# A change to a kernel

A Trainium2 kernel in raw Bass. Each change is traced through the code before it is run; then its result is given, and at the end why.

## The inputs

From the reference program:

~~~python
kernel_name = 'mk_vit_tower_cls_d1_tok_img256_r4_bac19c'
~~~

The reference program's inputs, by name, type and shape:

~~~text
x: float32 [8, 64, 128, 64]
cls_tok: float32 [1, 1, 64]
L0_tok_W: float32 [64, 1152]
L0_attn_WQ: float32 [64, 64]
L0_attn_WK: float32 [64, 64]
L0_attn_WV: float32 [64, 64]
L0_ffn_Wr: float32 [64, 8]
L0_ffn_br: float32 [8]
L0_ffn_W1: float32 [8, 64, 64]
L0_ffn_b1: float32 [8, 64]
L0_ffn_g1: float32 [8, 64]
L0_ffn_be1: float32 [8, 64]
L0_ffn_m1: float32 [8, 64]
L0_ffn_v1: float32 [8, 64]
L0_ffn_W2: float32 [8, 64, 64]
L0_ffn_b2: float32 [8, 64]
L0_ffn_g2: float32 [8, 64]
L0_ffn_be2: float32 [8, 64]
L0_ffn_m2: float32 [8, 64]
L0_ffn_v2: float32 [8, 64]
L0_ffn_Wo: float32 [8, 64, 64]
L0_ffn_bo: float32 [8, 64]
~~~

## The kernel

This version passes the check below. Parts that the changes do not touch are left out, as marked.

~~~python
from contextlib import ExitStack
import numpy as np
import concourse.bass as bass
from concourse import mybir
F32 = mybir.dt.float32
F32R = mybir.dt.float32r
ALU = mybir.AluOpType
ACT = mybir.ActivationFunctionType
AX = mybir.AxisListType.X
NB, C, T, V = 8, 64, 128, 64
D = 64
NTOK = 16
# ... lines 13 to 15 left out
NT = S // 128
# ... lines 17 to 20 left out
NEXP, NPAIR = 8, 4
CH = 512
QG = 4
# ... lines 24 to 36 left out
def tower(nc, x, cls_tok, tok_W, WQ, WK, WV, Wr, br, W1, b1, g1, be1, m1, v1,
          W2, b2, g2, be2, m2, v2, Wo, bo, ident_in, dft_in, out):
    ctx = ExitStack()
    def sb(name, shape, dt=F32):
        return ctx.enter_context(nc.sbuf_tensor(name, shape, dt))
# ... lines 42 to 45 left out
    with ctx:
# ... lines 47 to 52 left out
        xc = sb("xc", [128, NT, D])
        sq = sb("sq", [128, NT, D])
        e32 = [sb(f"e32_{i}", [128, NT, D]) for i in range(2)]
        gwp = sb("gwp", [128, QG, 2, 64])
        pick = sb("pick", [128, NPAIR, 2, D])
        bo2 = sb("bo2", [64, 2, D])
        xc2 = sb("xc2", [128, NT, D])
        e232 = sb("e232", [128, NT, D])
        facc = sb("facc", [128, 1, CH])
        eT = [sb(f"eT{i}", [128, CH]) for i in range(2)]
# ... lines 63 to 66 left out
        PT = [sb(f"PT{g}", [128, 4 * (g + 1), CH]) for g in range(2)]
        PTd = sb("PTd", [128, NT, CH])
        WB = PTd
        UT = sb("UT", [128, CH])
        U2 = [sb("U0", [128, CH]), UT]
# ... lines 72 to 74 left out
        E2T = sb("E2T", [128, NB, CH])
# ... lines 76 to 78 left out
        ident = sb("ident", [128, 128])
# ... lines 80 to 98 left out
        negc2 = sb("negc2", [128, NEXP])
        WrB = sb("WrB", [128, 2 * NEXP])
# ... lines 101 to 105 left out
        s1, c1 = bn_s[:, 0, :], bn_c[:, 0, :]
# ... lines 107 to 112 left out
        st = sb("st", [128, 4, NT])
        st2 = sb("st2", [128, 4, NT])
        pz = sb("pz", [128, 5, QG])
        pzl = sb("pzl", [128, 5, QG])
        cst = sb("cst", [128, 16])
# ... lines 118 to 123 stand in the diff
        ccx = sb("ccx", [8, D])
        e2c = sb("e2c", [8, D])
        e2cT = sb("e2cT", [64, 8])
        h1c = sb("h1c", [128, NPAIR, 8])
        t2c = sb("t2c", [64, NEXP, 8])
# ... lines 129 to 131 left out
        dgs, s2B = Hs[:, 0:CH], Hs[:, CH:CH + NPAIR * D]
        EPs = EP[:, :, :].rearrange("p a n -> p (a n)")
        Wraw = EPs[:, 2496:2496 + NF * C].rearrange("p (f c) -> p f c", c=C)
        turn = EPs[:, 0:2496].rearrange("p (a d) -> p a d", d=D)
        sumO = xc2[:, 0:5, :]
# ... lines 137 to 142 stand in the diff
              [EPs[:, CH * e:CH * e + CH] for e in range(NEXP)]]
        yT = [UT, Z[:, 0:CH]]
        Sp = [pb(f"Sp{i}", [128, 2 * CH]) for i in range(2)]
        PTB = pb("PTB", [128, 2 * CH])
        PTp = [PTB[:, CH * i:CH * i + CH] for i in range(2)]
        MM = pb("MM", [128, 2 * CH])
        M0, M1 = MM[:, 0:CH], MM[:, CH:2 * CH]
        L1p = [[Sp[i][:, CH * c:CH * c + CH] for c in range(2)] for i in range(2)]
# ... lines 151 to 167 left out
        s_ready, negm_done, exp_done, tri_done, p_done, pt_ready, pt_done = (
            sem(n) for n in "s_ready negm_done exp_done tri_done p_done pt_ready pt_done".split())
        u_ready, u_done, o_ready, p0_arg, p0_exp, p0_done, tot_done, rinv_done = (
# ... lines 171 to 174 left out
        n2_sum, n2_mean, n2_cent, n2_sq, n2_ss, n2_var, n2_rstd = (
            sem(n) for n in "n2_sum n2_mean n2_cent n2_sq n2_ss n2_var n2_rstd".split())
        e2_done, facc_done, e2t_ready, e2t_done = (
            sem(n) for n in "e2_done facc_done e2t_ready e2t_done".split())
        passed_pool, passed_dve, passed_pe = (
            sem(n) for n in "passed_pool passed_dve passed_pe".split())
        l1_ready, h1_done, l2_ready, t_done = (
            sem(n) for n in "l1_ready h1_done l2_ready t_done".split())
        l3_ready, y_done, ysum_done, tr_ready, o_done, hw_done = (
            sem(n) for n in "l3_ready y_done ysum_done tr_ready o_done hw_done".split())
        oc_done = sem("oc_done")
        st_out = [sem(f"st_out{i}") for i in range(2)]
        once = {
            "pool_steps": """const_set const_set const_set const_set ag_z gwp_z bo_z wr_z u0_z pick_made pick_made pick_made c_var c_rstd bn_var bn_m bn_rstd bn_scale bn_ms bn_shift
                bn_c2z bn_diag bn_w2
# ... lines 190 to 202 stand in the diff
            engine, = (steps for steps in once.values() if step in steps)
            return [0, *(place + 1 for place, name in enumerate(engine) if name == step)][max(n, 0)]
        def up_to_last(batches):
            return min(batches, NB) if isinstance(batches, int) else batches
        def at(value):
            return max(value, 0) if isinstance(value, int) else value
        def bc(ap, n):
            return ap.unsqueeze(2).to_broadcast([ap.shape[0], ap.shape[1], n])
        def bct(ap, n):
            return ap.unsqueeze(1).to_broadcast([ap.shape[0], n, ap.shape[1]])
        def Hb(b, t0=0, n=NT):
            return H[:, bass.ds(b, 1), t0 * D:(t0 + n) * D].rearrange("p a (t d) -> p (a t) d", d=D)
        def chunks(t):
            if t < QG:
# ... lines 217 to 224 stand in the diff
            return L2p[p % 2 if NPAIR * b + p >= NPAIR * (NB - 1) - 1 else 0]
        def place(t):
            return 2 * (t % QG) + t // QG
        def tile_of(p, down):
            return NT - 1 - p if down else p
        def chunks_at(p, down):
            if not down:
                return chunks(p)
            t = NT - 1 - p
# ... lines 234 to 240 stand in the diff
        @block.sync
        def _(sp):
            sp.dma_start(ident[:, :], ident_in).then_inc(ld_first, 16)
# ... lines 244 to 293 left out
        def _(pool):
# ... lines 295 to 299 left out
            pool.memset(agT[:, :], 0.0).then_inc(pool_steps, 1)
            pool.memset(gwp[:, :, :, :], 0.0).then_inc(pool_steps, 1)
# ... lines 302 to 308 stand in the diff
            pool.tensor_tensor(turn[:, 22:NANG, :], bct(eye2[:, :], NANG - 22), bc(dft[:, 22:NANG], D), ALU.mult).then_inc(turn_high, 1)
            pool.wait_ge(turn_high, 1)
            pool.tensor_copy(pick[0:64, :, :, :], eye2[0:64, 0:NEXP].rearrange("p (a s) -> p a s", s=2)
                             .unsqueeze(3).to_broadcast([64, NPAIR, 2, D])).then_inc(pool_steps, 1)
            for s in range(2):
                pool.tensor_copy(pick[64:128, :, 1 - s, :], eye2[64:128, NEXP + s:2 * NEXP:2]
                                 .unsqueeze(2).to_broadcast([64, NPAIR, D])).then_inc(pool_steps, 1)
            pool.wait_ge(pool_steps, nth("pick_made", 3))
            pool.wait_ge(dve_steps, nth("c_ss", 1))
            pool.tensor_scalar(st[:, 2, 0:1], st[:, 1, 0:1], 1.0 / D, EPS_LN, ALU.mult, ALU.add).then_inc(pool_steps, 1)
# ... lines 319 to 409 left out
            def last_batch(b):
                tri(b, 2, True)
                tri(b, 3, True)
                add_class(b - 1, 1)
                tri(b, 4, True)
# ... lines 415 to 425 stand in the diff
                pool.wait_ge(pv_done, 2 * b + order + 1)
                hb = Hb(b, QG * g, QG)
                pool.tensor_tensor(hb, hb, pv[:, :, :], ALU.add).then_inc(pvs_done, 1)
            def class_h():
                pool.wait_ge(dve_steps, nth("k_a0", 1))
                pool.tensor_tensor(ccx[:, :], v0B[0:8, :], clsS[:, 6:7].to_broadcast([8, D]), ALU.mult).then_inc(pool_steps, 1)
                pool.wait_ge(pool_steps, nth("k_h1", 1))
                pool.tensor_tensor(h2c[:, :], ccx[:, :], c0B[0:8, :], ALU.add).then_inc(pool_steps, 1)
            def class_rstd():
                pool.wait_ge(dve_steps, nth("k_ss", 1))
                pool.tensor_scalar(clsS[:, 10:11], clsS[:, 9:10], 1.0 / D, EPS_LN, ALU.mult, ALU.add).then_inc(pool_steps, 1)
# ... lines 437 to 468 left out
        def _(act):
            def copy(dst, src):
                return act.activation(dst, src, ACT.Copy)
# ... lines 472 to 517 left out
            def expo(b, q, p, down=False):
                act.wait_ge(negm_done, at(8 * b + p + 1))
                act.wait_ge(p_done, at(8 * b + p - 1))
                t = tile_of(p, down)
                n = 128 * t
                act.activation(EP[:, p % 2, n:n + 128], W4[p % 4][:, n:n + 128], ACT.Exp, bias=negm[q][:, t:t + 1],
                               scale=-1.0).then_inc(exp_done, 1)
                if t > 0:
                    act.activation(EP[:, p % 2, 0:n], W4[p % 4][:, 0:n], ACT.Exp, bias=negm[q][:, t:t + 1],
                                   scale=-1.0).then_inc(left_done, 1)
            def pt_copy(b, p, down=False):
                t = tile_of(p, down)
                for i, k0, n in chunks_at(p, down):
                    act.wait_ge(pt_ready, at(NCH * b + i + 1))
                    g, tq = t // QG, t % QG
                    if t in ((QG - 1,) if down else (0, QG)):
                        act.wait_ge(u_ready, at(2 * (b - 1) + g + 1))
                    copy((PTd if down and g else PT[g])[:, k0:k0 + n, 128 * tq:128 * tq + 128],
                         PTp[i % 2][:, 0:128 * n].rearrange("p (k q) -> p k q", q=128)).then_inc(pt_done, 1)
# ... lines 537 to 548 stand in the diff
            def ln2_sq(b):
                act.wait_ge(n2_cent, at(b + 1))
                act.wait_ge(e2t_ready, at(b))
                act.activation(e232[:, :, :], xc2[:, :, :], ACT.Square).then_inc(n2_sq, 1)
            def e2t_copy(b, bank):
                act.wait_ge(e2t_ready, at(b + 1))
# ... lines 555 to 561 stand in the diff
                               bias=c1[:, p:p + 1], scale=s1[:, p:p + 1]).then_inc(h1_done, 2)
            z_copy(0)
            act.wait_ge(pe_steps, nth("bn_T", 1))
            copy(bn[:, :, :, :], M1[:, 320:360].rearrange("p (n l a) -> p n l a", n=5, l=2)).then_inc(act_steps, 1)
            h_copy(0)
            act.wait_ge(pe_steps, nth("c_e0T", 1))
            copy(e0T[:, :], M1[0:64, 3 * D:3 * D + 128]).then_inc(act_steps, 1)
            ln1_sq(0, 0)
            act.wait_ge(pe_steps, nth("bn_rows", 1))
            copy(s2B, Q0[:, 0:NPAIR * D]).then_inc(act_steps, 1)
# ... lines 572 to 588 left out
            def pairs(b, q, y_next=True):
# ... lines 590 to 605 left out
                pt_copy(b, 4)
                sr_copy(b + 1, 1 - q, M1[:, 0:2 * NT])
# ... lines 608 to 615 stand in the diff
                if y_next:
                    h_copy(b + 2)
                pt_copy(b, 6)
                expo(b + 1, 1 - q, 0, not y_next)
# ... lines 620 to 655 left out
                pairs(2 * j + 2, 0)
# ... lines 657 to 678 stand in the diff
            copy(UT[:, :], M1[:, :]).then_inc(u_done, 1)
            pt_copy(b, 4, True)
# ... lines 681 to 715 stand in the diff
            for i in range(NPAIR):
                act.wait_ge(pe_steps, nth("q_bc", i + 1))
                copy(WB[:, 2 * i:2 * i + 2, :], Sp[i % 2][:, :].rearrange("p (e s) -> p e s", e=2)).then_inc(act_steps, 1)
            def y_copy(b):
                act.wait_ge(l3_ready, at(4 * b + 4))
                act.wait_ge(tr_ready, at(b - 1))
                copy(yT[b % 2][:, :], Q0 if b == NB - 1 else M1).then_inc(y_done, 1)
# ... lines 723 to 728 stand in the diff
                    h1_wide(n)
            y_copy(NB - 1)
        @block.vector
        def _(dve):
            dve.wait_ge(ld_first, 32)
            dve.tensor_tensor(eye2[:, :], ident[:, 0:D], ident[:, D:2 * D], ALU.add).then_inc(eye2_done, 1)
            dve.wait_ge(eye2_done, 1)
            dve.tensor_tensor(turn[:, 0:22, :], bct(eye2[:, :], 22), bc(dft[:, 0:22], D), ALU.mult).then_inc(turn_low, 1)
# ... lines 737 to 784 left out
            def mask(b, q, p, down=False):
                dve.wait_ge(tri_done, at(8 * b + p + 1))
                t = tile_of(p, down)
                if t > 0:
                    dve.wait_ge(left_done, at(7 * b + p + (1 if down else 0)))
                n = 128 * (t + 1)
                dve.scalar_tensor_tensor(out=W4[p % 4][:, 0:n], in0=W4[p % 4][:, 0:n], scalar=0.0, in1=EP[:, p % 2, 0:n],
                                         op0=ALU.not_equal, op1=ALU.mult,
                                         accum_out=rsum[q][:, t:t + 1]).then_inc(p_done, 1)
# ... lines 794 to 814 left out
            def o_norm(b, g):
                dve.wait_ge(o_ready, at(2 * b + g + 1))
                dve.wait_ge(h2_done, at(2 * b + g))
                dve.tensor_tensor(ot[:, :, :], M1[:, 0:QG * D].rearrange("p (t d) -> p t d", d=D), bc(pz[:, 3, :], D),
                                  ALU.mult).then_inc(ot_done, 1)
# ... lines 820 to 830 left out
            def ln2_e(b):
                dve.wait_ge(n2_rstd, at(b + 1))
                dve.tensor_tensor(e2tok, xc2[:, :, :].rearrange("p (c i) d -> p c i d", c=2),
                                  st2[:, 3, :].rearrange("p (c i) -> p c i", c=2).unsqueeze(3).to_broadcast([128, 2, QG, D]),
                                  ALU.mult).then_inc(e2_done, 1)
# ... lines 836 to 840 left out
            def class_max():
                dve.wait_ge(pe_steps, nth("k_r0T", 1))
                dve.tensor_reduce(clsS[:, 0:1], M0[0:8, 0:128], AX, ALU.min).then_inc(dve_steps, 1)
                dve.wait_ge(dve_steps, nth("k_max", 1))
                dve.tensor_scalar(clsS[:, 1:2], w00[0:8, 0:1], -SCALE, clsS[:, 0:1], ALU.mult, ALU.min).then_inc(dve_steps, 1)
                dve.wait_ge(dve_steps, nth("k_max2", 1))
                dve.scalar_tensor_tensor(out=clsS[:, 2:3], in0=w00[0:8, 0:1], scalar=SCALE, in1=clsS[:, 1:2],
                                         op0=ALU.mult, op1=ALU.add).then_inc(dve_steps, 1)
            def class_weight():
                dve.wait_ge(act_steps, nth("k_exp", 1))
                dve.scalar_tensor_tensor(out=clsS[:, 4:5], in0=w00[0:8, 0:1], scalar=0.0, in1=clsS[:, 3:4],
                                         op0=ALU.not_equal, op1=ALU.mult).then_inc(dve_steps, 1)
                dve.wait_ge(dve_steps, nth("k_p0", 1))
                dve.tensor_scalar(clsS[:, 5:6], clsS[:, 4:5], EPS_SUM, None, ALU.add).then_inc(dve_steps, 1)
                dve.wait_ge(dve_steps, nth("k_tot", 1))
                dve.reciprocal(clsS[:, 5:6], clsS[:, 5:6]).then_inc(dve_steps, 1)
                dve.wait_ge(dve_steps, nth("k_rc", 1))
                dve.tensor_tensor(clsS[:, 6:7], clsS[:, 4:5], clsS[:, 5:6], ALU.mult).then_inc(dve_steps, 1)
            def class_centre():
                dve.wait_ge(pool_steps, nth("k_h2", 1))
                dve.reduce_sum(clsS[:, 7:8], h2c[:, :], AX).then_inc(dve_steps, 1)
                dve.wait_ge(dve_steps, nth("k_sum", 1))
                dve.tensor_scalar(clsS[:, 8:9], clsS[:, 7:8], -1.0 / D, None, ALU.mult).then_inc(dve_steps, 1)
                dve.wait_ge(dve_steps, nth("k_mean", 1))
                dve.tensor_scalar(ccx[:, :], h2c[:, :], clsS[:, 8:9], None, ALU.add).then_inc(dve_steps, 1)
# ... lines 866 to 945 left out
            def last_ss(name, half):
                dve.wait_ge(act_steps, nth("t_sq" + name, 1))
                dve.reduce_sum(st[:, 1, half], sq[:, half, :], AX).then_inc(dve_steps, 1)
            def last_add(t, pz_, o):
                dve.scalar_tensor_tensor(out=H[:, b, D * t:D * t + D], in0=o, scalar=pz_[:, 3, t % QG:t % QG + 1],
                                         in1=H[:, b, D * t:D * t + D], op0=ALU.mult, op1=ALU.add,
                                         accum_out=st[:, 0, t:t + 1]).then_inc(dve_steps, 1)
            def last_e(c, half):
                dve.wait_ge(pool_steps, nth("t_rstd" + "BA"[c], 1))
                return dve.tensor_tensor(eltok[:, c, :, :], xc[:, half, :], bc(st[:, 3, half], D), ALU.mult)
            A, B = slice(QG, NT), slice(0, QG)
            class_arg(b - 1, 0, 1)
            smax(b, 1, 2, True)
            smax(b, 1, 3, True)
# ... lines 960 to 1029 stand in the diff
            dve.reciprocal(gs9[:, 2, :], gs9[:, 1, :]).then_inc(dve_steps, 1)
            dve.wait_ge(dve_steps, nth("q_rc", 1))
            for r in range(2):
                dve.tensor_tensor(gwp[:, :, r, 0:2 * NEXP].rearrange("p i (c e) -> p i c e", c=2),
                                  gl9[:, 0:NT, :].rearrange("p (i c) e -> p i c e", c=2),
# ... lines 1035 to 1042 stand in the diff
                    dve.wait_ge(l2_ready, at(8 * b + e + 1))
                    dve.wait_ge(l3_ready, at(4 * (b - 1) + p - 3))
                    dve.scalar_tensor_tensor(out=t2[b % 2][e], in0=l2_bank(b, p)[s], scalar=negc2[:, e:e + 1], in1=WB[:, e, :],
                                             op0=ALU.max, op1=ALU.mult).then_inc(t_done, 1)
            def y_sum(b):
                dve.wait_ge(y_done, at(b + 1))
                dve.tensor_tensor(yT[b % 2][:, :], yP[b // (NB - 1)][0], yT[b % 2][:, :], ALU.add).then_inc(ysum_done, 1)
# ... lines 1050 to 1078 left out
        def _(pe):
            ON = dict(start=True, stop=True)
# ... lines 1081 to 1181 left out
            def score(b, q, p, down=False):
# ... lines 1183 to 1192 left out
            def p_turn(b, p, late=0, paired=False, down=False):
                for i, k0, n in chunks_at(p, down):
# ... lines 1195 to 1210 left out
                    for k in range(n):
                        ins = pe.transpose(PTp[i % 2][:, 128 * k:128 * k + 128],
# ... lines 1213 to 1223 stand in the diff
                nk = QG * (g + 1)
                hi = nk if hi is None else hi
                if paired:
                    pe.wait_ge(pt_done, at(NCH * b + (NCH if g else QG)))
# ... lines 1228 to 1230 left out
                elif lo == 0:
                    pe.wait_ge(pt_done, at(NCH * b + (NCH if g else QG)))
                    pe.wait_ge(ot_done, at(2 * b + g))
                    if g == 0:
# ... lines 1235 to 1242 stand in the diff
                                    start=(k < 2), stop=(k >= nk - 2), skip_group_check=True)
# ... lines 1244 to 1250 stand in the diff
            def e2_turn(b, bank, paired=False, e2=e232):
                pe.wait_ge(e2_done, at(b + 1))
                if paired:
                    pe.wait_ge(negm_done, at(8 * (b + 2) + 1))
                for i in range(QG):
                    ins = pe.transpose(bank[:, 128 * i:128 * i + 128], e2[:, 2 * i:2 * i + 2, :], ident[:, :])
                ins.then_inc(e2t_ready, 1)
# ... lines 1258 to 1314 left out
            def layer1(n, free=None):
                b, p = n // NPAIR, n % NPAIR
                pe.wait_ge(e2t_done, b + 1)
# ... lines 1318 to 1328 stand in the diff
                        ins = pe.matmul(l1_bank(n)[64 * s:64 * s + 64, CH * c:CH * c + CH],
                                        W1f[rows, 128 * p + 64 * s:128 * p + 64 * s + 64], E2T[rows, b, :], **ON)
                ins.then_inc(l1_ready, 2)
# ... lines 1332 to 1354 left out
            def pairs(b, q, y_next=True, y_more=True):
# ... lines 1356 to 1381 left out
                p_turn(b, 5, paired=True)
                if y_next:
                    y_piece(b + 2, q, 6)
# ... lines 1385 to 1398 stand in the diff
                if not y_next:
                    pe.wait_ge(dve_steps, nth("bn_bo", 2))
                e2_turn(b - 1, Sp[0] if y_next else M0, paired=y_next)
# ... lines 1402 to 1406 left out
                if y_next:
                    pe.wait_ge(e2t_done, at(b))
# ... lines 1409 to 1417 left out
            def layer2(b, p):
                if b == 0 and p == 0:
                    pe.wait_ge(dve_steps, nth("c_m", 2))
                elif b == 0 and p == 1:
                    pe.wait_ge(dve_steps, nth("q_wbc", 1))
                elif b == 0 and p == 2:
                    pe.wait_ge(t_done, 2)
                else:
# ... lines 1426 to 1432 stand in the diff
                        half = 64 * (1 - s if c else s)
                        ins = pe.matmul(l2_bank(b, p)[c][half:half + 64, :], W2f[rows, p, :], h1[b % 4][rows, c, p, :], **ON)
                        if s == 1:
                            ins.then_inc(l2_ready, 1)
            def layer3(b, j):
                if j == 0 and b == 0:
                    pe.wait_ge(oc_done, 1)
                    pe.wait_ge(dve_steps, nth("q_wbc", 1))
# ... lines 1441 to 1457 left out
            def turn_out(b):
# ... lines 1459 to 1462 left out
                for i in range(QG):
                    ins = pe.transpose(yP[b // (NB - 1)][0][:, 128 * i:128 * i + 128], yT[b % 2][:, 128 * i:128 * i + 128], ident[:, :])
# ... lines 1465 to 1471 stand in the diff
                    rows = slice(64 * r, 64 * r + 64)
                    ins = pe.matmul(L1p[i % 2][r], pick[rows, i, :, :], wT[rows, :], **ON)
                ins.then_inc(pe_steps, 1)
            score(b, 1, 2, True)
# ... lines 1476 to 1493 stand in the diff
            for k in range(NT):
                q0 = 128 * max(0, k - QG)
                top = D if k % 4 in (1, 2) else 0
# ... lines 1497 to 1518 stand in the diff
            for i in range(1, QG):
                ins = pe.matmul(M0[:, D * i:D * i + D], U2[0][:, 128 * i:128 * i + 128], WVT[:, :], **ON)
# ... lines 1521 to 1550 stand in the diff
                for s in range(2):
# ... lines 1552 to 1565 stand in the diff
            pe.wait_ge(act_steps, nth("q_wTc", 1))
            for i in range(QG):
# ... lines 1568 to 1573 stand in the diff
            weight_rows(3)
            pe.wait_ge(t_done, 4)
            pe.wait_ge(pool_steps, nth("c_t", 1))
            for e in range(NEXP):
# ... lines 1578 to 1580 left out
            layer2(0, 3)
            pe.wait_ge(act_steps, nth("c_y", 1))
# ... lines 1583 to 1592 stand in the diff
                    layer1(n)
                layer2(b, 2)
                turn_out(b - 1)
                for n in L1_AT[b][1]:
# ... lines 1597 to 1627 left out
~~~

## The check

Each version is built for the chip and then run in the instruction-level simulator with its race detector on. The run must end, and the outputs must be finite and agree with the reference within bounds. A version can fail by a data race, a semaphore race, a deadlock, NaN or inf, wrong values, a read of memory that it has not written, or a refusal by the build. The simulator fills memory that was never written with NaN and refuses most reads of bytes that still belong to an earlier tile.

## Change 1, to the kernel above

~~~diff
--- before.py
+++ after.py
@@ -118,6 +118,7 @@
         gl9 = sb("gl9", [128, 9, NEXP])
         gw9 = sb("gw9", [128, 9, NEXP])
         gs9 = sb("gs9", [128, 3, 9])
+        glx = sb("glx", [128, 2, NT * NEXP])
         f64 = sb("f64", [64, 128])
         clsS = sb("clsS", [8, 16])
         h2c = sb("h2c", [8, D])
@@ -137,6 +138,7 @@
         wT = EPs[:, 0:CH]
         wTc = EPs[0:NEXP, CH:CH + 128]
         e2tok = e232[:, :, :].rearrange("p (i c) d -> p c i d", c=2)
+        XT = eT
         eltok = e32[0][:, :, :].rearrange("p (i c) d -> p c i d", c=2)
         O32 = [xc, xc2]
         t2 = [[(G[e // 2] if e < 4 else SN[:, (e - 4) // 2, :])[:, CH * (e % 2):CH * (e % 2) + CH] for e in range(NEXP)],
@@ -190,13 +192,13 @@
                 k_h1 k_h2 k_var k_rstd t_varA t_rstdA t_varB t_rstdB c_t""".split(),
             "act_steps": """c_sq a_copied a_copied a_copied a_copied bn_Tc c_e0Tc
                 bn_row bn_neg bn_neg bn_neg bn_neg bn_c2 bn_c2 c_ag c_ag c_vecc c_vecc
-                k_exp t_uac t_ubc k_sq t_sqA t_sqB k_eTc q_cmc q_exp q_wTa q_wTc q_bcc q_bcc q_bcc q_bcc c_y""".split(),
+                k_exp t_uac t_ubc t_sqA k_sq q_x6c t_sqB q_x7c q_cmc q_cmc q_exp q_wTa q_wTc q_bcc q_bcc q_bcc q_bcc c_y""".split(),
             "dve_steps": """c_sum c_mean c_cent wef_done wef_done wef_done c_ss c_e0 c_w00p c_w00
-                bn_bo bn_bo k_max k_max2 k_neg k_p0 k_tot k_rc k_a0 k_sum k_mean k_cent
-                t_hA t_hA t_hA t_hA t_meanA t_centA t_hB t_hB t_hB t_ssA t_hB t_meanB t_centB k_ss t_ssB k_e2 t_e c_hs c_ha c_h1
-                q_lga q_lgb q_mx q_sub c_m c_m q_sum q_rc q_w q_w q_wc q_wTd q_wbc""".split(),
-            "pe_steps": """a_ready bn_T c_e0T bn_rows c_vec q_bo k_r0T t_ua t_ub t_oa t_ob k_eT c_l1 q_lf q_lg c_l2
-                q_wT q_bc q_wb q_bc q_bc q_bc c_l3 c_tr""".split(),
+                bn_bo bn_bo k_max k_max2 k_neg k_p0 k_tot k_rc k_a0
+                t_hA t_hA t_hA t_hA t_meanA t_centA k_sum k_mean k_cent t_hB t_hB t_hB t_hB t_meanB t_centB k_ss t_ssA t_ssB k_e2
+                q_lga q_x q_add q_x q_add q_mx q_sub t_e q_sum q_rc q_w q_w q_wc c_hs c_ha c_h1 q_wTd c_m c_m q_wbc""".split(),
+            "pe_steps": """a_ready bn_T c_e0T bn_rows c_vec q_bo k_r0T t_ua t_ub t_oa t_ob q_x6 q_x7 k_eT q_lg q_lc c_l1
+                q_wT c_l2 q_bc q_wb q_bc q_bc q_bc c_l3 c_tr""".split(),
         }
         pool_steps, act_steps, dve_steps, pe_steps = (sem(engine) for engine in once)
         def nth(step, n):
@@ -217,8 +219,8 @@
                 return [(t, 0, t + 1)]
             return [(QG + 2 * (t - QG), 0, QG), (QG + 2 * (t - QG) + 1, QG, t - QG + 1)]
         NCH = 12
-        L1_AT = {b: (range(10 + 3 * b, 12 + 3 * b), range(12 + 3 * b, 13 + 3 * b)) for b in range(1, 5)}
-        L1_AT.update({5: (range(25, 27), range(27, 29)), 6: (range(29, 31), range(31, 32)), 7: ((), ())})
+        L1_AT = {b: (range(10 + 3 * b, 12 + 3 * b), range(12 + 3 * b, 13 + 3 * b)) for b in range(1, 6)}
+        L1_AT.update({6: (range(28, 30), range(30, 32)), 7: ((), ())})
         def l2_bank(b, p):
             if (b, p) == (0, 1):
                 return yP[0]
@@ -234,7 +236,11 @@
             if t >= QG:
                 return [(2 * p, 0, QG), (2 * p + 1, QG, t - QG + 1)]
             return [(QG + p, 0, t + 1)]
-        NMID = 5
+        NMID = 4
+        L1_ORDER = [0, 1, 2, 3, 5, 7, 4, 6, 8, 9, 10, 12, 11, *range(13, 32)]
+        def l1_bank_free(n):
+            seen = [m for m in L1_ORDER[NMID:L1_ORDER.index(n)] if m % 2 == n % 2]
+            return 2 * L1_ORDER.index(seen[-1]) + 2 if seen else 0
         def l1_bank(n):
             return PTB if n < NMID else Sp[n % 2]
         block = ctx.enter_context(nc.Block())
@@ -302,7 +308,7 @@
             pool.memset(bo2[:, :, :], 0.0).then_inc(pool_steps, 1)
             pool.wait_ge(pool_steps, nth("bo_z", 1))
             pool.memset(WrB[:, :], 0.0).then_inc(pool_steps, 1)
-            pool.memset(U2[0][:, 0:128], 0.0).then_inc(pool_steps, 1)
+            pool.memset(PT[0][:, 1, 0:128], 0.0).then_inc(pool_steps, 1)
             pool.memset(facc[:, :, :], 0.0).then_inc(facc_done, 1)
             pool.wait_ge(ld_first, 32)
             pool.wait_ge(eye2_done, 1)
@@ -415,11 +421,11 @@
                 add_tokens(b - 1, 1)
                 tri(b, 5, True)
                 add_up(b, 1, pz, 0)
+                class_h()
                 tri(b, 6, True)
                 tri(b, 7, True)
+                add_up(b, 0, pzl, 1)
                 ln2_rstd(b - 1)
-                class_h()
-                add_up(b, 0, pzl, 1)
             def add_up(b, g, pz_, order):
                 pool.wait_ge(a0_done, 2 * b + order + 1)
                 pool.tensor_tensor(pv[:, :, :], bc(pz_[:, 4, :], D), bct(v0B[:, :], QG), ALU.mult).then_inc(pv_done, 1)
@@ -537,12 +543,7 @@
             def u_copy(b, g):
                 act.wait_ge(u_ready, at(2 * b + g + 1))
                 act.wait_ge(o_ready, at(2 * b + g - 1))
-                if g == 0:
-                    act.wait_ge(pool_steps, nth("u0_z", 1))
-                    copy(U2[0][0:64, :], M1[0:64, :]).then_inc(u_done, 1)
-                    copy(U2[0][64:128, 128:CH], M1[64:128, 128:CH]).then_inc(u_done, 1)
-                else:
-                    copy(U2[1][:, :], M1[:, :]).then_inc(u_done, 1)
+                copy(U2[g][:, :], M1[:, :]).then_inc(u_done, 1)
             def class_exp(b, g):
                 act.wait_ge(p0_arg, at(2 * b + g + 1))
                 act.activation(pz[:, 1, :], pz[:, 0, :], ACT.Exp).then_inc(p0_exp, 1)
@@ -555,7 +556,7 @@
                 copy(E2T[:, bass.ds(b, 1), :], bank[:, 0:CH].unsqueeze(1)).then_inc(e2t_done, 1)
             def h1_wide(n):
                 b, p = n // NPAIR, n % NPAIR
-                act.wait_ge(l1_ready, 2 * n + 2)
+                act.wait_ge(l1_ready, 2 * L1_ORDER.index(n) + 2)
                 if b > 3:
                     act.wait_ge(l2_ready, 8 * (b - 4) + 2 * p + 2)
                 act.activation(h1[b % 4][:, :, p, :], l1_bank(n)[:, :].rearrange("p (c s) -> p c s", c=2), ACT.Relu,
@@ -608,8 +609,6 @@
                 expo(b, q, 6)
                 pt_copy(b, 5)
                 expo(b, q, 7)
-                if not y_next:
-                    h1_wide(1)
                 if y_next:
                     z_copy(b + 2)
                 u_copy(b, 0)
@@ -657,22 +656,25 @@
             pairs(NB - 3, 1)
             pairs(NB - 2, 0, y_next=False)
             b = NB - 1
+            A, B = slice(QG, NT), slice(0, QG)
             def last_sq(name, half):
                 act.wait_ge(dve_steps, nth("t_cent" + name, 1))
                 act.activation(sq[:, half, :], xc[:, half, :], ACT.Square).then_inc(act_steps, 1)
             class_exp(b - 1, 1)
             pt_copy(b, 0, True)
+            expo(b, 1, 2, True)
             pt_copy(b, 1, True)
-            expo(b, 1, 2, True)
             expo(b, 1, 3, True)
             u_copy(b - 1, 1)
-            h1_wide(2)
+            h1_wide(1)
+            act.wait_ge(dve_steps, nth("k_neg", 1))
+            act.activation(clsS[:, 3:4], clsS[:, 2:3], ACT.Exp).then_inc(act_steps, 1)
             pt_copy(b, 2, True)
+            expo(b, 1, 4, True)
             pt_copy(b, 3, True)
-            expo(b, 1, 4, True)
             expo(b, 1, 5, True)
             class_exp(b, 0)
-            h1_wide(3)
+            h1_wide(2)
             ln2_sq(b - 1)
             act.wait_ge(u_ready, 2 * b + 1)
             act.wait_ge(o_ready, 2 * b)
@@ -681,35 +683,35 @@
             expo(b, 1, 6, True)
             pt_copy(b, 5, True)
             expo(b, 1, 7, True)
-            act.wait_ge(dve_steps, nth("k_neg", 1))
-            act.activation(clsS[:, 3:4], clsS[:, 2:3], ACT.Exp).then_inc(act_steps, 1)
             act.wait_ge(p0_arg, 2 * b + 2)
             act.activation(pzl[:, 1, :], pzl[:, 0, :], ACT.Exp).then_inc(p0_exp, 1)
-            h1_wide(4)
+            h1_wide(3)
             pt_copy(b, 6, True)
+            pt_copy(b, 7, True)
             act.wait_ge(pe_steps, nth("t_ua", 1))
             copy(U2[0][:, 128:CH], M0[:, 128:CH]).then_inc(act_steps, 1)
-            pt_copy(b, 7, True)
             act.wait_ge(pe_steps, nth("t_ub", 1))
-            copy(U2[0][0:64, 0:128], Sp[0][0:64, 0:128]).then_inc(act_steps, 1)
-            h1_wide(5)
+            copy(U2[0][:, 0:128], Sp[0][:, 0:128]).then_inc(act_steps, 1)
+            last_sq("A", A)
             act.wait_ge(dve_steps, nth("k_cent", 1))
             act.activation(e2c[:, :], ccx[:, :], ACT.Square).then_inc(act_steps, 1)
-            last_sq("A", slice(QG, NT))
-            e2t_copy(b - 1, M1)
-            last_sq("B", slice(0, QG))
-            h1_wide(6)
+            h1_wide(5)
+            act.wait_ge(pe_steps, nth("q_x6", 1))
+            copy(XT[0][:, :], PTp[0][:, :]).then_inc(act_steps, 1)
+            last_sq("B", B)
+            act.wait_ge(pe_steps, nth("q_x7", 1))
+            copy(XT[1][:, :], M1[:, :]).then_inc(act_steps, 1)
+            h1_wide(7)
             act.wait_ge(pe_steps, nth("k_eT", 1))
             copy(e2cT[:, :], PTp[0][0:64, 128:136]).then_inc(act_steps, 1)
             copy(f64[:, :], PTp[0][0:64, 144:272]).then_inc(act_steps, 1)
-            h1_wide(7)
+            h1_wide(4)
+            h1_wide(6)
             h1_wide(8)
-            e2t_copy(b, M1)
-            h1_wide(9)
             act.wait_ge(dve_steps, nth("q_sub", 1))
             act.activation(gl9[:, :, :], gl9[:, :, :], ACT.Exp).then_inc(act_steps, 1)
+            h1_wide(9)
             h1_wide(10)
-            h1_wide(11)
             act.wait_ge(pe_steps, nth("q_wT", 1))
             copy(wT[:, 0:256], M0[:, 0:256]).then_inc(act_steps, 1)
             copy(wTc[:, :], M0[0:NEXP, 256:384]).then_inc(act_steps, 1)
@@ -723,6 +725,9 @@
             act.wait_ge(pe_steps, nth("c_l3", 1))
             copy(yTc[:, :], M1[0:64, 128:136]).then_inc(act_steps, 1)
             h1_wide(12)
+            h1_wide(11)
+            act.wait_ge(e2t_ready, NB)
+            copy(E2T[:, NB - 2:NB, :], Sp[1][:, :].rearrange("p (b s) -> p b s", b=2)).then_inc(e2t_done, 2)
             for b in range(1, NB):
                 y_copy(b - 1)
                 for n in (*L1_AT[b][0], *L1_AT[b][1]):
@@ -960,70 +965,67 @@
             mask(b, 1, 2, True)
             p0_rest(b - 1, 0, 1)
             mask(b, 1, 3, True)
+            class_max()
             smax(b, 1, 4, True)
             smax(b, 1, 5, True)
-            o_norm(b - 1, 1)
             class_arg(b, 1, 1, 0)
             mask(b, 1, 4, True)
+            o_norm(b - 1, 1)
+            mask(b, 1, 5, True)
             ln2_centre(b - 1)
-            mask(b, 1, 5, True)
-            class_max()
             smax(b, 1, 6, True)
             p0_rest(b, 1, 1, 0)
+            class_weight()
             smax(b, 1, 7, True)
             class_arg(b, 1, 0, 1, pzl)
+            mask(b, 1, 6, True)
             ln2_ss(b - 1)
-            mask(b, 1, 6, True)
-            class_weight()
             mask(b, 1, 7, True)
             p0_rest(b, 1, 0, 1, pzl)
-            class_centre()
             dve.wait_ge(pvs_done, 2 * b + 1)
             dve.wait_ge(o_ready, 2 * b + 1)
             for t in range(QG, NT):
                 last_add(t, pz, M1[:, D * (t - QG):D * (t - QG) + D])
             dve.wait_ge(dve_steps, nth("t_hA", QG))
             last_centre("A", A)
-            ln2_e(b - 1)
+            class_centre()
             dve.wait_ge(pvs_done, 2 * b + 2)
             dve.wait_ge(pe_steps, nth("t_oa", 1))
             for t in range(1, QG):
                 last_add(t, pzl, M0[:, D * t:D * t + D])
-            last_ss("A", A)
             dve.wait_ge(pe_steps, nth("t_ob", 1))
             last_add(0, pzl, Sp[0][:, CH:CH + D])
             dve.wait_ge(dve_steps, nth("t_hB", QG))
             last_centre("B", B)
             class_ss()
+            last_ss("A", A)
             last_ss("B", B)
             dve.wait_ge(pool_steps, nth("k_rstd", 1))
             dve.tensor_scalar(e2c[:, :], ccx[:, :], clsS[:, 11:12], None, ALU.mult).then_inc(dve_steps, 1)
-            dve.wait_ge(e2t_done, NB - 1)
-            dve.wait_ge(facc_done, NB - 1)
-            dve.tensor_tensor(facc[:, 0, :], facc[:, 0, :], E2T[:, b - 1, :], ALU.add).then_inc(facc_done, 1)
-            last_e(1, A).then_inc(dve_steps, 1)
-            dve.wait_ge(pe_steps, nth("c_l1", 1))
-            dve.tensor_tensor(h1c[:, :, :], PTp[1][:, 352:384].rearrange("p (a n) -> p a n", n=8), bc(s1, 8), ALU.mult).then_inc(dve_steps, 1)
-            dve.wait_ge(dve_steps, nth("c_hs", 1))
-            dve.tensor_tensor(h1c[:, :, :], h1c[:, :, :], bc(c1, 8), ALU.add).then_inc(dve_steps, 1)
-            dve.wait_ge(dve_steps, nth("c_ha", 1))
-            dve.tensor_scalar(h1c[:, :, :], h1c[:, :, :], 0.0, None, ALU.max).then_inc(dve_steps, 1)
-            last_e(0, B).then_inc(e2_done, 1)
-            dve.wait_ge(pe_steps, nth("q_lf", 1))
+            ln2_e(b - 1)
+            def router_part(i, logits, rstd):
+                dve.tensor_tensor(glx[:, i, :].rearrange("p (i c e) -> p i c e", i=QG, c=2),
+                                  logits.rearrange("p (c i e) -> p i c e", i=QG, c=2),
+                                  rstd.rearrange("p (c i) -> p i c", c=2).unsqueeze(3).to_broadcast([128, QG, 2, NEXP]),
+                                  ALU.mult).then_inc(dve_steps, 1)
+            def router_add(i):
+                dve.scalar_tensor_tensor(out=gl9[:, 0:NT, :], in0=glx[:, i, :].rearrange("p (t e) -> p t e", e=NEXP),
+                                         scalar=1.0 / NB, in1=gl9[:, 0:NT, :], op0=ALU.mult, op1=ALU.add).then_inc(dve_steps, 1)
+            dve.wait_ge(pe_steps, nth("q_lc", 1))
             dve.scalar_tensor_tensor(out=gl9[:, :, :], in0=M0[:, 0:72].rearrange("p (t e) -> p t e", e=NEXP), scalar=1.0 / NB,
                                      in1=bct(brB[:, :], 9), op0=ALU.mult, op1=ALU.add).then_inc(dve_steps, 1)
-            dve.wait_ge(pe_steps, nth("q_lg", 1))
-            dve.wait_ge(dve_steps, nth("q_lga", 1))
-            dve.scalar_tensor_tensor(out=gl9[:, 0:NT, :], in0=M0[:, 0:64].rearrange("p (t e) -> p t e", e=NEXP),
-                                     scalar=1.0 / NB, in1=gl9[:, 0:NT, :], op0=ALU.mult, op1=ALU.add).then_inc(dve_steps, 1)
-            dve.wait_ge(dve_steps, nth("q_lgb", 1))
+            router_part(0, M0[:, 128:192], st2[:, 3, :])
+            dve.wait_ge(dve_steps, nth("q_x", 1))
+            router_add(0)
+            dve.wait_ge(pool_steps, nth("t_rstdB", 1))
+            router_part(1, M1[:, 0:64], st[:, 3, :])
+            dve.wait_ge(dve_steps, nth("q_x", 2))
+            router_add(1)
+            dve.wait_ge(dve_steps, nth("q_add", 2))
             dve.reduce_max(gs9[:, 0, :], gl9[:, :, :], AX).then_inc(dve_steps, 1)
             dve.wait_ge(dve_steps, nth("q_mx", 1))
             dve.tensor_tensor(gl9[:, :, :], gl9[:, :, :], bc(gs9[:, 0, :], NEXP), ALU.subtract).then_inc(dve_steps, 1)
-            dve.wait_ge(pe_steps, nth("c_l2", 1))
-            for s in range(2):
-                dve.tensor_tensor(t2c[:, s:NEXP:2, :], (PTp[s][0:64, 0:32]).rearrange("p (a n) -> p a n", n=8),
-                                  bc(negc2[0:64, s:NEXP:2], 8), ALU.max).then_inc(dve_steps, 1)
+            last_e(1, A).then_inc(dve_steps, 1)
             dve.wait_ge(act_steps, nth("q_exp", 1))
             dve.reduce_sum(gs9[:, 1, :], gl9[:, :, :], AX).then_inc(dve_steps, 1)
             dve.wait_ge(dve_steps, nth("q_sum", 1))
@@ -1035,8 +1037,19 @@
                                   gs9[:, 2, 0:NT].rearrange("p (i c) -> p i c", c=2).unsqueeze(3).to_broadcast([128, QG, 2, NEXP]),
                                   ALU.mult).then_inc(dve_steps, 1)
             dve.tensor_tensor(gw9[:, NT:NT + 1, :], gl9[:, NT:NT + 1, :], bc(gs9[:, 2, NT:NT + 1], NEXP), ALU.mult).then_inc(dve_steps, 1)
+            dve.wait_ge(pe_steps, nth("c_l1", 1))
+            dve.tensor_tensor(h1c[:, :, :], PTp[1][:, 352:384].rearrange("p (a n) -> p a n", n=8), bc(s1, 8), ALU.mult).then_inc(dve_steps, 1)
+            dve.wait_ge(dve_steps, nth("c_hs", 1))
+            dve.tensor_tensor(h1c[:, :, :], h1c[:, :, :], bc(c1, 8), ALU.add).then_inc(dve_steps, 1)
+            dve.wait_ge(dve_steps, nth("c_ha", 1))
+            dve.tensor_scalar(h1c[:, :, :], h1c[:, :, :], 0.0, None, ALU.max).then_inc(dve_steps, 1)
             dve.wait_ge(pe_steps, nth("q_wT", 1))
             dve.tensor_copy(wT[:, 256:CH], M1[:, 0:256]).then_inc(dve_steps, 1)
+            dve.wait_ge(pe_steps, nth("c_l2", 1))
+            for s in range(2):
+                dve.tensor_tensor(t2c[:, s:NEXP:2, :], (PTp[s][0:64, 0:32]).rearrange("p (a n) -> p a n", n=8),
+                                  bc(negc2[0:64, s:NEXP:2], 8), ALU.max).then_inc(dve_steps, 1)
+            last_e(0, B).then_inc(e2_done, 1)
             def gated(b, p):
                 for s in range(2):
                     e = 2 * p + s
@@ -1213,11 +1226,11 @@
                                            W4[p % 4][:, 128 * (k0 + k):128 * (k0 + k) + 128], ident[:, :])
                     ins.then_inc(pt_ready, 1)
             def u_last(tiles, bank, lo):
-                products = [(k, max(lo, 128 * k)) for k in range(tiles)]
+                products = [(k, max(lo, 128 * k if k != 1 else 0)) for k in range(max(tiles, 2))]
                 for k, q0 in products:
                     top = D if k in (1, 2) else 0
                     ins = pe.matmul(bank[top:top + D, q0:max(lo + 128, CH if lo else 128)], e32[1][:, place(k), :],
-                                    PT[0][:, k, q0:max(lo + 128, CH if lo else 128)], start=(k < 2), stop=(k >= tiles - 2),
+                                    PT[0][:, k, q0:max(lo + 128, CH if lo else 128)], start=(k < 2), stop=(k >= len(products) - 2),
                                     skip_group_check=True)
                 ins.then_inc(pe_steps, 1)
             def u_group(b, q, g, lo=0, hi=None, paired=False):
@@ -1235,8 +1248,10 @@
                         pe.wait_ge(g0_done, up_to_last(b + 2))
                     else:
                         pe.wait_ge(e2t_done, at(b))
+                if g == 0 and lo == 0:
+                    pe.wait_ge(pool_steps, nth("u0_z", 1))
                 for k in range(lo, hi):
-                    q0 = 128 * max(0, k - QG * g)
+                    q0 = 128 * max(0, k - QG * g) if (g, k) != (0, 1) else 0
                     top = D if k % 4 in (1, 2) else 0
                     half = slice(top, top + D)
                     ins = pe.matmul(M1[half, q0:CH], e32[q][:, place(k), :], PT[g][:, k, q0:CH],
@@ -1244,7 +1259,7 @@
                 if hi == nk:
                     ins.then_inc(u_ready, 1)
             def o_group(b, g):
-                pe.wait_ge(u_done, at(3 * b + g + 2))
+                pe.wait_ge(u_done, at(2 * b + g + 1))
                 for i in range(QG):
                     ins = pe.matmul(M1[:, D * i:D * i + D], U2[g][:, 128 * i:128 * i + 128], WVT[:, :], **ON)
                 ins.then_inc(o_ready, 1)
@@ -1318,11 +1333,15 @@
                 if n < NMID:
                     pe.wait_ge(pt_done, free)
                 else:
-                    pe.wait_ge(h1_done, 2 * n - 2)
+                    pe.wait_ge(h1_done, l1_bank_free(n))
+                if n == 4:
+                    pe.wait_ge(dve_steps, nth("t_hB", QG))
                 if n == 12:
                     pe.wait_ge(act_steps, nth("q_bcc", 3))
+                if n == 11:
+                    pe.wait_ge(act_steps, nth("q_bcc", 4))
                 if n == 13:
-                    pe.wait_ge(act_steps, nth("q_bcc", 4))
+                    pe.wait_ge(e2t_done, NB)
                 for s in range(2):
                     for c in range(2):
                         rows = slice(64 * c, 64 * c + 64)
@@ -1385,14 +1404,10 @@
                 u_group(b, q, 0, paired=True)
                 if y_next:
                     y_piece(b + 2, q, 7)
-                else:
-                    layer1(1, NCH * b + 8)
                 score(b + 1, 1 - q, 0, not y_next)
                 score(b + 1, 1 - q, 1, not y_next)
                 if y_next:
                     z_turn(b + 2)
-                else:
-                    pe.wait_ge(h1_done, 4)
                 p_turn(b, 6, paired=True)
                 o_group(b, 0)
                 p_turn(b, 7, paired=True)
@@ -1426,7 +1441,7 @@
                     pe.wait_ge(t_done, at(8 * b + 2 * p - (2 if NPAIR * b + p >= NPAIR * (NB - 1) - 1 else 0)))
                 if (b, p) == (NB - 2, 3):
                     pe.wait_ge(h1_done, 8 * (NB - 1) + 6)
-                pe.wait_ge(h1_done, 8 * b + 2 * p + 2)
+                pe.wait_ge(h1_done, 2 * L1_ORDER.index(NPAIR * b + p) + 2)
                 for c in range(2):
                     for s in range(2):
                         rows = slice(64 * s, 64 * s + 64)
@@ -1465,7 +1480,7 @@
                 ins.then_inc(tr_ready, 1)
             def weight_rows(i):
                 if i < 2:
-                    pe.wait_ge(h1_done, 22 + 2 * i)
+                    pe.wait_ge(h1_done, l1_bank_free(12 - i))
                 else:
                     pe.wait_ge(act_steps, nth("q_bcc", i - 1))
                 for r in range(2):
@@ -1476,18 +1491,18 @@
             score(b, 1, 3, True)
             p_turn(b, 0, paired=True, down=True)
             p_turn(b, 1, paired=True, down=True)
-            u_group(b - 1, 0, 1, paired=True)
-            layer1(2, NCH * b + 4)
-            score(b, 1, 4, True)
-            score(b, 1, 5, True)
-            pe.wait_ge(h1_done, 6)
-            p_turn(b, 2, paired=True, down=True)
-            p_turn(b, 3, paired=True, down=True)
             pe.wait_ge(r0_done, NB)
             pe.wait_ge(e2t_done, b - 1)
             pe.transpose(M0[0:8, 0:128], r0min[:, :], ident[:, :]).then_inc(pe_steps, 1)
+            u_group(b - 1, 0, 1, paired=True)
+            layer1(1, NCH * b + 4)
+            score(b, 1, 4, True)
+            score(b, 1, 5, True)
+            pe.wait_ge(h1_done, 4)
+            p_turn(b, 2, paired=True, down=True)
             o_group(b - 1, 1)
-            layer1(3, NCH * b + 8)
+            p_turn(b, 3, paired=True, down=True)
+            layer1(2, NCH * b + 8)
             score(b, 1, 6, True)
             score(b, 1, 7, True)
             pe.wait_ge(ot_done, 2 * b)
@@ -1497,22 +1512,21 @@
                 ins = pe.matmul(M1[top:top + D, q0:CH], e32[1][:, place(k), :], PTd[:, k, q0:CH],
                                 start=(k < 2), stop=(k >= NT - 2), skip_group_check=True)
             ins.then_inc(u_ready, 1)
-            pe.wait_ge(h1_done, 8)
+            pe.wait_ge(h1_done, 6)
             p_turn(b, 4, paired=True, down=True)
             p_turn(b, 5, paired=True, down=True)
-            pe.wait_ge(u_done, 3 * b + 1)
+            pe.wait_ge(u_done, 2 * b + 1)
             for i in range(QG):
                 ins = pe.matmul(M1[:, D * i:D * i + D], UT[:, 128 * i:128 * i + 128], WVT[:, :], **ON)
             ins.then_inc(o_ready, 1)
-            layer1(4, NCH * b + 10)
-            pe.wait_ge(h1_done, 10)
+            layer1(3, NCH * b + 10)
+            pe.wait_ge(h1_done, 8)
             p_turn(b, 6, paired=True, down=True)
-            pe.wait_ge(negm_done, 8 * NB)
-            layer1(5)
             pe.wait_ge(pt_done, NCH * b + 11)
             pe.wait_ge(dve_steps, nth("k_max", 1))
             u_last(QG, M0, 128)
             p_turn(b, 7, paired=True, down=True)
+            pe.wait_ge(negm_done, 8 * NB)
             pe.wait_ge(pt_done, NCH * NB)
             u_last(1, Sp[0], 0)
             pe.wait_ge(act_steps, nth("t_uac", 1))
@@ -1521,30 +1535,44 @@
             ins.then_inc(pe_steps, 1)
             pe.wait_ge(act_steps, nth("t_ubc", 1))
             pe.matmul(Sp[0][:, CH:CH + D], U2[0][:, 0:128], WVT[:, :], **ON).then_inc(pe_steps, 1)
-            pe.wait_ge(dve_steps, nth("t_hA", QG))
-            e2_turn(b - 1, M1)
-            pe.wait_ge(dve_steps, nth("t_hB", QG))
-            layer1(6)
+            layer1(5)
+            def x_turn(x, bank):
+                for i in range(QG):
+                    ins = pe.transpose(bank[:, 128 * i:128 * i + 128], x[:, 2 * i:2 * i + 2, :], ident[:, :])
+                ins.then_inc(pe_steps, 1)
+            pe.wait_ge(n2_cent, b)
+            x_turn(xc2, PTp[0])
+            layer1(7)
+            pe.wait_ge(dve_steps, nth("t_centB", 1))
+            x_turn(xc, M1)
+            layer1(4)
+            pe.wait_ge(act_steps, nth("q_x6c", 1))
+            pe.wait_ge(facc_done, NB - 1)
+            for i in range(QG):
+                pe.matmul(M0[:, 16 * i:16 * i + 16], facc[:, 0, 128 * i:128 * i + 128], WrB[:, :], **ON)
+            for i in range(QG):
+                pe.matmul(M0[:, 128 + 16 * i:144 + 16 * i], XT[0][:, 128 * i:128 * i + 128], WrB[:, :], **ON)
             pe.wait_ge(dve_steps, nth("k_e2", 1))
             pe.transpose(PTp[0][0:64, 128:136], e2c[:, :], ident[0:8, 0:8])
             pe.matmul(PTp[0][0:64, 144:272], e2c[:, :], onesf[0:8, 0:128], **ON).then_inc(pe_steps, 1)
-            layer1(7)
-            pe.wait_ge(act_steps, nth("q_cmc", 1))
+            pe.wait_ge(act_steps, nth("q_x7c", 1))
+            for i in range(QG):
+                ins = pe.matmul(M1[:, 16 * i:16 * i + 16], XT[1][:, 128 * i:128 * i + 128], WrB[:, :], **ON)
+            ins.then_inc(pe_steps, 1)
+            pe.wait_ge(act_steps, nth("q_cmc", 2))
+            pe.matmul(M0[:, 64:72], f64[:, :], WrB[0:64, 0:NEXP], **ON).then_inc(pe_steps, 1)
+            layer1(6)
             for p in range(NPAIR):
                 ins = pe.matmul(PTp[1][:, 352 + 8 * p:360 + 8 * p], W1f[0:64, 128 * p:128 * p + 128], e2cT[:, :], **ON)
             ins.then_inc(pe_steps, 1)
             layer1(8)
-            pe.wait_ge(facc_done, NB)
+            layer1(9)
+            layer1(10)
+            pe.wait_ge(dve_steps, nth("q_w", 2))
             for i in range(QG):
-                pe.matmul(M0[:, 16 * i:16 * i + 16], facc[:, 0, 128 * i:128 * i + 128], WrB[:, :], **ON)
-            pe.matmul(M0[:, 64:72], f64[:, :], WrB[0:64, 0:NEXP], **ON).then_inc(pe_steps, 1)
-            e2_turn(b, M1, e2=e32[0])
-            layer1(9)
-            pe.wait_ge(e2t_done, NB)
-            pe.wait_ge(dve_steps, nth("q_lga", 1))
-            for i in range(QG):
-                ins = pe.matmul(M0[:, 16 * i:16 * i + 16], E2T[:, b, 128 * i:128 * i + 128], WrB[:, :], **ON)
-            ins.then_inc(pe_steps, 1)
+                pe.transpose((M0, M1)[i // 2][:, 128 * (i % 2):128 * (i % 2) + 128], gwp[:, i, :, :], ident[:, :])
+            pe.wait_ge(dve_steps, nth("q_wc", 1))
+            pe.transpose(M0[0:NEXP, 256:384], gw9[:, NT, :], ident[:, :]).then_inc(pe_steps, 1)
             pe.wait_ge(pool_steps, nth("bn_w2", 1))
             pe.wait_ge(dve_steps, nth("c_h1", 1))
             for p in range(NPAIR):
@@ -1552,14 +1580,6 @@
                     rows = slice(64 * s, 64 * s + 64)
                     ins = pe.matmul(PTp[s][0:64, 8 * p:8 * p + 8], W2f[rows, p, :], h1c[rows, p, :], **ON)
             ins.then_inc(pe_steps, 1)
-            layer1(10)
-            layer1(11)
-            layer2(0, 0)
-            pe.wait_ge(dve_steps, nth("q_w", 2))
-            for i in range(QG):
-                pe.transpose((M0, M1)[i // 2][:, 128 * (i % 2):128 * (i % 2) + 128], gwp[:, i, :, :], ident[:, :])
-            pe.wait_ge(dve_steps, nth("q_wc", 1))
-            pe.transpose(M0[0:NEXP, 256:384], gw9[:, NT, :], ident[:, :]).then_inc(pe_steps, 1)
             pe.wait_ge(act_steps, nth("q_wTa", 1))
             pe.wait_ge(dve_steps, nth("q_wTd", 1))
             weight_rows(0)
@@ -1568,6 +1588,7 @@
                 pe.matmul(M0[:, 128 * i:128 * i + 128], wT[0:64, 128 * i:128 * i + 128], bo2[:, :, :], **ON)
             pe.matmul(M1[:, 0:D], wTc[:, :], bo2[0:NEXP, 0, :], **ON).then_inc(pe_steps, 1)
             weight_rows(1)
+            layer2(0, 0)
             layer2(0, 1)
             weight_rows(2)
             layer2(0, 2)
@@ -1583,10 +1604,20 @@
             pe.transpose(M1[0:8, 192:192 + D], yTc[:, :], ident[0:64, 0:64]).then_inc(pe_steps, 1)
             layer1(12)
             layer3(0, 0)
+            layer1(11)
             layer3(0, 1)
+            def last_turns():
+                pe.wait_ge(h1_done, l1_bank_free(13))
+                pe.wait_ge(e2_done, NB)
+                for c, e2 in enumerate((e232, e32[0])):
+                    for i in range(QG):
+                        ins = pe.transpose(L1p[1][c][:, 128 * i:128 * i + 128], e2[:, 2 * i:2 * i + 2, :], ident[:, :])
+                ins.then_inc(e2t_ready, 2)
             for b in range(1, NB):
                 layer2(b, 0)
                 layer3(b - 1, 2)
+                if b == 1:
+                    last_turns()
                 layer3(b - 1, 3)
                 layer2(b, 1)
                 for n in L1_AT[b][0]:
~~~

### Trace

1. The diff in order.
 - Adds `glx` (2*64*4 = 512 bytes per partition) and the alias `XT = eT`.
 - Reorders the `once` tables for ACT, DVE and PE.
 - Changes `L1_AT`, sets `NMID` from 5 to 4, and adds `L1_ORDER` and `l1_bank_free`.
 - Pool: the zero memset moves from `U2[0][:, 0:128]` to `PT[0][:, 1, 0:128]`; `class_h` and `add_up` move.
 - ACT: `u_copy` becomes one copy; `h1_wide` waits by order index; the last batch is reordered; copies of `XT` and a joint copy of E2T batches 6 and 7 are added.
 - DVE: reorder, plus `router_part` and `router_add`.
 - PE: `u_last`, `u_group`, `o_group` counts, layer-1 waits, `x_turn`, router matmuls on M0 and M1, and `last_turns` on Sp[1].

2. Do the step tables match issue order?
 - ACT issues k_exp, t_uac, t_ubc, t_sqA, k_sq, q_x6c, t_sqB, q_x7c, two q_cmc, q_exp, wTa, wTc, four q_bcc, c_y: the list.
 - DVE issues k_max..k_a0, four t_hA, mean, cent, k_sum..k_cent, four t_hB, mean, cent, k_ss, t_ssA, t_ssB, k_e2, q_lga, q_x, q_add, q_x, q_add, q_mx, q_sub, t_e, q_sum, q_rc, two q_w, q_wc, c_hs..c_h1, q_wTd, two c_m: the list.
 - PE issues k_r0T, t_ua, t_ub, t_oa, t_ob, q_x6, q_x7, k_eT, q_lg, q_lc, c_l1, q_wT, c_l2, q_bc, q_wb: the list.

3. Is the zero block of PT kept? `pt_copy` for t=0 writes k=0, columns 0:128; t=1 writes k=0..1, columns 128:256. Nothing printed writes k=1, columns 0:128. The readers wait: `pe.wait_ge(pool_steps, nth("u0_z", 1))`. In `u_group` g=0, k=1 now starts M1[64:128, 0:512], so the full-row copy reads written bytes. `u_last(1, Sp[0], 0)` gives k=0 and 1, both q0=0, rows 0:64 and 64:128; all 128 rows of the copy are written. `u_last(4, M0, 128)` starts at 128,128,256,384, with k=2 adding under k=1 and k=3 under k=0. The per-quadrant bits of the Trainium skill's PSUM page agree, since the halves are rows 0:64 and 64:128.

4. `u_done` counts. One increment per copy: 14 after batch 6, so `o_group(6,1)` waits 2*6+1+1 = 14. The UT copy makes 15, and PE waits 2*7+1 = 15. Closed.

5. Layer-1 order. PE issues 0,1,2,3,5,7,4,6,8,9,10,12,11,13.., and ACT's `h1_wide` follows it. Free values: n=5 → 0, 7 → 10, 4 → 0 plus `t_hB`, 6 → 14, 8 → 16, 9 → 12, 10 → 18. `weight_rows(0)` waits 22 (n=10, Sp[0]) and `weight_rows(1)` waits 20 (n=9, Sp[1]). n=12 waits q_bcc 3, n=11 q_bcc 4, n=13 26. The loops give 13–15, 16–18, .., 25–27, 28–31, each once. n=28 in ACT waits l2_ready 26, from layer2(3,0), already issued.

6. Last-batch cycle?
 - PE issues scores 2 and 3, turns 0 and 1, then the r0 transpose. DVE reaches `class_max` after mask 3, fed by expo 3, which ACT issues after `pt_copy(b,1)`. The transpose waits `r0_done`, whose producer is left out; nothing printed puts it after this point. M0 is free because e2t_done 6 is waited.
 - ACT's k_exp follows `h1_wide(1)`; layer1(1) waits pt_done 88, which ACT's first two copies give.
 - Pool's `add_tokens(b-1,1)` precedes tri 5; DVE issues `o_norm(b-1,1)` after mask 4 and before mask 5, so no cycle.
 - Pool's `class_h` precedes tri 6; DVE issues `class_weight` before mask 6. The second `add_up` needs `p0_rest` after mask 7, and tri 7 is ahead of it. `ln2_rstd` then precedes DVE's `ln2_e`.
 - `h1_done` 4, 6, 8 match widths 1, 2, 3. No cycle found.

7. Does the later `o_norm` read an overwritten `pz[:, 3]`? Between stand `class_arg(b, ...)` and mask 4; the class argument is row 0, as `class_exp` shows with `pz[:, 0, :]`. `p0_rest(b, ...)` comes after `o_norm`. The body of `class_arg` is left out.

8. PSUM around the router.
 - x6 goes into PTp[0] after pt_done 96; the next writer (k_eT) follows q_x6c.
 - x7 goes into M1 after t_centB, hence after the t_hA reads; the M1 logits wait q_x7c.
 - M0 logits follow t_hB, and DVE reads M0 and M1 only after q_lc. PE rewrites both only after q_w 2, past the logits reads.
 - c_l1 on PTp[1] is read by DVE before c_h1, and c_l2 waits c_h1.
 - layer1(4) on Sp[0] waits t_hB 4, so the Sp[0][:, 512:576] read has finished.
 - Each DVE instruction has one PSUM input, and outputs are fp32 in SBUF.

9. Are the router values right? xc2 and xc are in natural tile order, so X block i holds tiles 2i and 2i+1, and the 64 logits are tile-major. `"p (c i e) -> p i c e"` maps tile 4c+i to slot 2i+c, the order that facc's logits have through `e2tok`. The rstd view `"p (c i) -> p i c"` agrees. Scaling by rstd after the matmul is linear. facc_done 7 means memset plus batches 0..5, and XT adds 6 and 7. `router_part(1)` waits t_rstdB, above t_rstdA in the Pool list. Each add waits its q_x, whose count includes the previous gl9 write.

10. `XT` over `eT`: PE's last printed score is batch 7's, issued before x6; the Trainium skill's TensorE page states matmuls complete in program order, and ACT writes after q_x6. Any other aliases of eT would be in lines left out.

11. `last_turns`. It waits h1_done 26, so n=11 has left Sp[1], and e2_done 8. e2_done 7 came from `ln2_e`; 8 needs both. eltok's other half is t_e, below q_w, already waited by PE. e2t_ready goes 6 → 8, and ACT waits 8 after `h1_wide(11)`. e2t_done goes 6 → 8, and layer1(13) waits 8. DVE issues the last e before gating, so PE's wait can be met.

12. Weighing: no fault is certain in the printed lines. The riskiest new accesses are the k=1 read of PT's zero block, closed by the u0_z wait, and the Sp[1] turn, closed by `l1_bank_free(13)`. Left-out lines (the `r0_done` producer, setup aliases, the space total with 512 more bytes) keep some doubt. The forecast is a pass.

Verdict before the run: it passes the check (chance of passing: 82 in 100).

### Result

The version passed the check.

## Why change 1 passed

A near version deadlocked:

~~~text
DeadlockException: Deadlock detected!
simulate(): machine quiescent with 17 timeline(s) still parked — deadlock:
  Core 0: PE waits for ACT, ACT waits for PE.
  The program has branches, so an instruction said to be still to come may never run.
  Core 0: PE is stuck at I-4233 (Matmult, kernel.py:1485): h1_done (Sem173) is 22 and must be >= 24. ACT I-1468 (Activation, kernel.py:561) would add 2, but comes 5 instructions after I-1460, where ACT is stuck; 19 more instructions would add to it.
[cut]
~~~

From that version to this one:

~~~diff
--- before.py
+++ after.py
@@ -220,5 +220,6 @@
             return [(QG + 2 * (t - QG), 0, QG), (QG + 2 * (t - QG) + 1, QG, t - QG + 1)]
         NCH = 12
-        L1_AT = {b: (range(11 + 3 * b, 13 + 3 * b), range(13 + 3 * b, 14 + 3 * b)) if b < NB - 1 else ((), ()) for b in range(1, NB)}
+        L1_AT = {b: (range(10 + 3 * b, 12 + 3 * b), range(12 + 3 * b, 13 + 3 * b)) for b in range(1, 6)}
+        L1_AT.update({6: (range(28, 30), range(30, 32)), 7: ((), ())})
         def l2_bank(b, p):
             if (b, p) == (0, 1):
@@ -237,5 +238,5 @@
             return [(QG + p, 0, t + 1)]
         NMID = 4
-        L1_ORDER = [0, 1, 2, 3, 5, 7, 4, 6, *range(8, 32)]
+        L1_ORDER = [0, 1, 2, 3, 5, 7, 4, 6, 8, 9, 10, 12, 11, *range(13, 32)]
         def l1_bank_free(n):
             seen = [m for m in L1_ORDER[NMID:L1_ORDER.index(n)] if m % 2 == n % 2]
@@ -725,7 +726,7 @@
             copy(yTc[:, :], M1[0:64, 128:136]).then_inc(act_steps, 1)
             h1_wide(12)
+            h1_wide(11)
             act.wait_ge(e2t_ready, NB)
             copy(E2T[:, NB - 2:NB, :], Sp[1][:, :].rearrange("p (b s) -> p b s", b=2)).then_inc(e2t_done, 2)
-            h1_wide(13)
             for b in range(1, NB):
                 y_copy(b - 1)
@@ -1338,4 +1339,6 @@
                 if n == 12:
                     pe.wait_ge(act_steps, nth("q_bcc", 3))
+                if n == 11:
+                    pe.wait_ge(act_steps, nth("q_bcc", 4))
                 if n == 13:
                     pe.wait_ge(e2t_done, NB)
@@ -1478,5 +1481,5 @@
             def weight_rows(i):
                 if i < 2:
-                    pe.wait_ge(h1_done, l1_bank_free(12 + i))
+                    pe.wait_ge(h1_done, l1_bank_free(12 - i))
                 else:
                     pe.wait_ge(act_steps, nth("q_bcc", i - 1))
@@ -1602,15 +1605,18 @@
             layer1(12)
             layer3(0, 0)
-            pe.wait_ge(act_steps, nth("q_bcc", 4))
-            pe.wait_ge(e2_done, NB)
-            for c, e2 in enumerate((e232, e32[0])):
-                for i in range(QG):
-                    ins = pe.transpose(L1p[1][c][:, 128 * i:128 * i + 128], e2[:, 2 * i:2 * i + 2, :], ident[:, :])
-            ins.then_inc(e2t_ready, 2)
+            layer1(11)
             layer3(0, 1)
-            layer1(13)
+            def last_turns():
+                pe.wait_ge(h1_done, l1_bank_free(13))
+                pe.wait_ge(e2_done, NB)
+                for c, e2 in enumerate((e232, e32[0])):
+                    for i in range(QG):
+                        ins = pe.transpose(L1p[1][c][:, 128 * i:128 * i + 128], e2[:, 2 * i:2 * i + 2, :], ident[:, :])
+                ins.then_inc(e2t_ready, 2)
             for b in range(1, NB):
                 layer2(b, 0)
                 layer3(b - 1, 2)
+                if b == 1:
+                    last_turns()
                 layer3(b - 1, 3)
                 layer2(b, 1)
~~~

The easiest place to break was the handover of the Sp banks from layer 1 to the weight rows. `weight_rows(1)` writes Sp[1], and ACT copies `q_bcc` out of it before it reaches `h1_wide(12)`. So its wait may ask only for widths that ACT issues before those copies.

The passing line is `pe.wait_ge(h1_done, l1_bank_free(12 - i))`. With 12 before 11 in `L1_ORDER`, i=0 gives `l1_bank_free(12)` = 22 (n=10) and i=1 gives `l1_bank_free(11)` = 20 (n=9). ACT issues both widths before the `q_wT` copies.

The near version used `12 + i`: `l1_bank_free(13)` found 11 at index 11 and asked for 24. The message shows 22, which is 11 widths. The 20 increments still to come match widths 12, 13 and the 18 in its `L1_AT`, so width 11 was not among ACT's widths. The next increment was likely `h1_wide(12)`, behind the copy where ACT was stuck, likely the second `q_bcc`, which needs `weight_rows(1)`.

The rule comes from the code and the message: an in-order engine cannot give an increment that lies behind its own blocked wait. Here 12 and 11 follow the weight rows on both engines, guarded by `q_bcc` 3 and 4, and `last_turns` waits 26, given by `h1_wide(11)`, which ACT issues before its `e2t_ready` wait.

The trace in hindsight. The forecast was right. Step 5 decided it: the recount gives 22 and 20 for the weight rows and 26 for n=13, and the printed PE and ACT orders agree. Step 11 closes the Sp[1] turn. Step 5 did not spell out that widths 9 and 10 precede ACT's `q_bcc` copies, the order the near version's wait violated, though the printed ACT lines show it. Steps 6, 7 and 10 left doubts on unprinted lines: the `r0_done` producer, the body of `class_arg`, any other aliases of `eT`. Step 12 added the space total. The pass settles these for the simulator's run only; the chip is not run.

To carry over. When the order of bank users is permuted and wait values are computed from that order, recompute each wait and check that the increment it asks for is issued, on the other engine, before that engine's first wait on the work being held back.
